# Graph neural network forward pass with edges sorted on chip

A Trainium2 kernel in raw Bass, and a series of changes to it. Each change is traced through the code, then its result is given.

The kernel ranks 206250 edges by adjacency cell: VectorE builds one-hot rows in `cell_oh`, TensorE multiplies them into PSUM banks, and VectorE's `select` reduces each bank to a slot position in `pos16`. GpSimd scatters edge records to DRAM by these positions, and `build_adjacency` turns them into dense adjacency blocks. Five graph convolutions follow; in each, TensorE's `project` fills `bank[2]` and `bank[3]`, VectorE scales them into `hs`, and `conv(k)` multiplies adjacency tiles from `a_ring4` with `hs`. Edge passes and an attention stage then use the sorted records. Every engine runs its own instruction stream, and counting semaphores such as `v_sel`, `p_rk`, `n_mm` and `n_ev` carry all the ordering between them.

## The inputs

The reference program's inputs, by name, type and shape:

~~~text
x: float32 [6250, 64]
src: int32 [206250]
dst: int32 [206250]
edge_attr_5: float32 [206250, 5]
edge_attr_64: float32 [206250, 64]
edge_weight: float32 [206250]
L0_gnn_W1: float32 [64, 64]
L0_gnn_b1: float32 [64]
L0_gnn_W2: float32 [64, 64]
L0_gnn_b2: float32 [64]
L0_gnn_W3: float32 [64, 64]
L0_gnn_b3: float32 [64]
L1_gnn_W1: float32 [64, 64]
L1_gnn_b1: float32 [64]
L1_gnn_W2: float32 [64, 64]
L1_gnn_b2: float32 [64]
L2_gnn_Wh: float32 [64, 64]
L2_gnn_bh: float32 [64]
L2_gnn_Wm: float32 [64, 64]
L2_gnn_bm: float32 [64]
L2_gnn_We: float32 [192, 64]
L2_gnn_be: float32 [64]
L2_gnn_Wl: float32 [64, 64]
L2_gnn_r1_W1: float32 [64, 64]
L2_gnn_r1_b1: float32 [64]
L2_gnn_r1_W2: float32 [64, 64]
L2_gnn_r1_b2: float32 [64]
L2_gnn_r2_W1: float32 [64, 64]
L2_gnn_r2_b1: float32 [64]
L2_gnn_r2_W2: float32 [64, 64]
L2_gnn_r2_b2: float32 [64]
L2_gnn_r3_W1: float32 [64, 64]
L2_gnn_r3_b1: float32 [64]
L2_gnn_r3_W2: float32 [64, 64]
L2_gnn_r3_b2: float32 [64]
L3_gnn_W_lin: float32 [64, 128]
L3_gnn_b_lin: float32 [128]
L3_gnn_W_edge: float32 [5, 128]
L3_gnn_b_edge: float32 [128]
L3_gnn_att: float32 [1, 2, 128]
L3_gnn_bias: float32 [64]
~~~

## The kernel

This version passes the check below. Parts that the changes do not touch are left out, as marked.

~~~python
from contextlib import ExitStack
import concourse.bass as bass
from concourse import mybir
F32 = mybir.dt.float32
BF16 = mybir.dt.bfloat16
F16 = mybir.dt.float16
I32 = mybir.dt.int32
ALU = mybir.AluOpType
ACT = mybir.ActivationFunctionType
AX = mybir.AxisListType
P = 128
D = 64
N = 6250
E = 206250
NH = -(-N // P)
NP = NH * P
LAST = N - (NH - 1) * P
U = 8
BC = 96
NB = -(-E // (P * BC))
CE = NB * BC
EP = CE * P
EI = CE // (2 * U)
PAIR = 2 * P
TMAX = (E + NH * (PAIR - 1)) // P
TT = -(-TMAX // (2 * U)) * 2 * U
TI = TT // (2 * U)
TX = TT + 2 * U
SLOTS = TT * P
PAD_LO = 200.0
RW = 72
RD = 2
NB5 = 5
HEADS = 2
LN_EPS = 1e-5
SLOPE = 0.2
BIG = 1e30
CH = 4
CHUNKS = [(c, min(CH, NH - c)) for c in range(0, NH, CH)]
NCH = len(CHUNKS)
LA = HEADS * D + HEADS * NB5 + HEADS
LAS = 160
TQ = TT // 4
PAIRS = U // 2
HI_BITS = 6
assert NH <= 1 << HI_BITS and PAIRS * HI_BITS <= 24 and TQ <= 512
PW = HEADS * D + 2 * HEADS
TAIL = LA - HEADS * D
MS, ND = 256, 512
NBS, NBD = -(-NP // MS), -(-NP // ND)
NCELL = NBS * NBD
K1 = NCELL + 1
UT = 2
NU = -(-((E + NCELL * UT * P) // (UT * P)) // 4) * 4
NUB = -(-(NU + 1) // P)
NT = NU * UT
ASLOTS = NT * P
BLK = MS // P * ND
PAD_S = 300.0
DIG = 3
QUAD = 4
assert BC % (2 * U) == 0 and BC + DIG <= P
BIGPOS = float(1 << 26)
PART = 5
FULL = NBD - 1
TAILS = [(0, 0, 13), (0, 13, 12), (1, 0, 13), (1, 13, 11)]
PARTS = FULL * PART + len(TAILS)
LASTSUB = (NP - FULL * ND) // P
assert LASTSUB == 1 and NH == 2 * NBS - 1
assert NBS == PART * 5 and FULL % 4 == 0 and PARTS % 4 == 0
TR_L2, TR_MEAN, TR_BACK, TR_ATT, TR_TAIL = 5, 6, 7, 8, 9
EV_PQ, EV_ATT, EV_TAIL = 5, 7, 8
class Chain:
    def __init__(self, eng, sem):
        self.eng, self.sem, self.n, self.base = eng, sem, 0, None
    def __call__(self, ins):
        ins.then_inc(self.sem, 1)
        self.n += 1
        self.eng.wait_ge(self.sem, self.n if self.base is None else self.base + self.n)
def build(nc, a, out):
    ctx = ExitStack()
    with ctx:
        def sb(name, shape, dt=F32):
            return ctx.enter_context(nc.sbuf_tensor(name, shape, dt))
        def sem(name):
            return ctx.enter_context(nc.semaphore(name))
        rec_a = nc.dram_tensor("rec_a", (ASLOTS, RD), F32).ap()
        unit_cell = nc.dram_tensor("unit_cell", (P, NUB), F32).ap()
        adj = nc.dram_tensor("adj", (NCELL + 4, P, BLK), F32).ap()
        rec_src = nc.dram_tensor("rec_src", (SLOTS, RW), F32).ap()
        q_table = [nc.dram_tensor(f"q_table{k}", (NP, D), F32).ap() for k in range(2)]
        aj_table = nc.dram_tensor("aj_table", (NP, HEADS), F32).ap()
        h_table = nc.dram_tensor("h_table", (NP, HEADS * D), F32).ap()
# ... lines 94 to 99 left out
        not_first = sb("not_first", [P, 1])
        arena = sb("arena", [P, 12 * CE + TT])
        col = lambda n, dt=F32: arena[:, n * CE:(n + 1) * CE].bitcast(dt)
        hi_f = [col(4), col(2)]
        lo_f = [col(5), col(3)]
        key_i = [col(1, I32), col(0, I32)]
        key_f0 = col(7)
        s_in, d_in = col(6), arena[:, 11 * CE + TT:12 * CE + TT]
        s_blk, d_blk, cell_f = col(8), col(9), col(10)
        cell_cols = arena[:, 10 * CE:11 * CE + U]
        tmp_i = col(11, I32)
        pos_a = col(1, I32)
        cell_bc = col(8)[:, 0:P * NUB]
        not_new = col(9)[:, 0:P * NUB]
        target = col(10, I32)[0:1, 0:P * NUB]
        trash = col(2)[0:1, 0:P * NUB]
        goes = col(4)[0:1, 0:P * NUB]
        mask = col(8, I32)
        scan = col(9)
        zeros = col(10)
        pos_f = col(11)
        hi_scratch = arena[0:1, 11 * CE:11 * CE + TT]
        tile_ge = arena[:, 9 * CE:9 * CE + TT]
        pos_i = [None, key_i[1]]
        tail_ring = [arena[:, r * PART * BLK:r * PART * BLK + 13 * P].rearrange("p (c x) -> p c x", c=13) for r in range(4)]
        a_ring4 = [arena[:, r * PART * BLK:(r + 1) * PART * BLK].rearrange("p (c x) -> p c x", c=PART) for r in range(4)]
        FT = [arena[0:D, n * NP:(n + 1) * NP] for n in range(3)]
        acc_a = arena[:, 0:NH * LA]
        alpha_all = arena[:, NH * LA:NH * LA + TX * HEADS]
# ... lines 129 to 171 left out
        onehot = sb("onehot", [P, 2, U, P])
        onehot_t = sb("onehot_t", [P, U * P])
        attr_t = sb("attr_t", [D, U * P])
        pay = sb("pay", [P, 2, U, RW])
        a5 = sb("a5", [P, 2, U, NB5])
        gat_flat = gat[:].rearrange("p q u d -> p (q u d)")
        oh_flat = onehot[:].rearrange("p q u l -> p (q u l)")
        oh16 = onehot[:].rearrange("p q u l -> p (q u l)").bitcast(BF16)
        bh_hi = oh16[:, 0:2 * U * NH].rearrange("p (q u h) -> p q u h", q=2, u=U)
        bh_lo = oh16[:, 2 * U * P:4 * U * P].rearrange("p (q u l) -> p q u l", q=2, u=U)
        zero_bf = sb("zero_bf", [P, ND // P * D], BF16)
        tile_iota = oh_flat[:, 0:TT]
        junk = [onehot_t[:].bitcast(BF16)[:, n * K1:(n + 1) * K1] for n in range(6)]
        junk += [gat_flat[:, 512:1024].bitcast(BF16)[:, n * K1:(n + 1) * K1] for n in range(2)]
        le_out = onehot_t[:, 0:NCELL]
        hT = attr_t[:].rearrange("d (q n) -> d q n", q=2)
        tail_t = onehot_t[0:TAIL, :].rearrange("d (q n) -> d q n", q=2)
        zed, msg = [gat[:, q].rearrange("p u d -> p (u d)")[:, U * D:2 * U * D].rearrange("p (u d) -> p u d", u=U)
                    for q in range(2)]
        row_of = lambda n, dt=F32: hs[:].rearrange("p h d -> p (h d)")[0:1, 1024 + n * K1:1024 + (n + 1) * K1].bitcast(dt)
        h16 = h[:].rearrange("p h d -> p (h d)").bitcast(BF16)
        counts = h16[:, 0:NB * K1].rearrange("p (b k) -> p b k", b=NB)
        gat16 = gat_flat.bitcast(BF16)
        block_cnt = hs[:].rearrange("p h d -> p (h d)")[0:NB, 1024 + 5 * K1:1024 + 6 * K1]
        digits = gat16[0:NB, 0:DIG * K1].rearrange("p (g k) -> p g k", g=DIG)
        base_i = gat_flat[0:NB, 2 * K1:3 * K1].bitcast(I32)
        part_i = gat_flat[0:NB, 3 * K1:4 * K1].bitcast(I32)
        acc16 = acc[:].rearrange("p h d -> p (h d)").bitcast(F16)
        cell_oh = acc16[:, 0:2 * U * K1].rearrange("p (q j k) -> p q j k", q=2, j=U)
        s_oh = acc16[:, 0:2 * UT * MS].rearrange("p (q t s) -> p q t s", q=2, t=UT)
        d_oh = acc16[:, 2 * UT * MS:2 * UT * (MS + ND)].rearrange("p (q t s) -> p q t s", q=2, t=UT)
# ... lines 203 to 208 left out
        bank = [ctx.enter_context(nc.psum_tensor(f"bank{n}", [P, 512], F32)) for n in range(8)]
        w_conv = [sb(f"w_conv{k}", [D, D]) for k in range(5)]
        b_conv = [sb(f"b_conv{k}", [P, D]) for k in range(5)]
        CONVS = ["L0_gnn_W1", "L0_gnn_W2", "L0_gnn_W3", "L1_gnn_W1", "L1_gnn_W2"]
        MLPS = ["h", "r1_1", "r1_2", "m", "r2_1", "r2_2", "r3_1", "r3_2"]
# ... lines 214 to 300 left out
        PASSES = (5, 6, 7, 8)
# ... lines 302 to 315 left out
        W_LOADS = 2 * len(CONVS) + 2 * len(MLPS) + 14
        def hold(eng, s, value):
            eng.wait_ge(s, value)
            eng.sem_inc(s_passed, 1)
        def run_ahead(eng, ahead, now, after=None):
            def group(i, q, more=True):
                now(i, q)
                if more:
                    ahead(i + q, 1 - q)
                if after:
                    after(i, q)
# ... lines 327 to 332 left out
        def buckets(eng, t, i, q):
            word = eng.value_load(hi_row[t][0:1, bass.ds(i * 2 + q, 1)], min_val=0, max_val=(1 << 24) - 1)
            return [nc.s_assert_within((word >> (HI_BITS * p)) & ((1 << HI_BITS) - 1), 0, NH - 1,
                                       skip_runtime_bounds_check_because="the chip packed bucket numbers below NH")
                    for p in range(PAIRS)]
        block = ctx.enter_context(nc.Block())
        def nodes_rows(t):
            return t.rearrange("(h l) d -> l h d", l=P)
        @block.sync
        def _(sp):
# ... lines 343 to 348 left out
            sp.wait_ge(s_fillable, 2)
            sp.dma_start(rec_a.rearrange("(p t) r -> p t r", p=P), tab_a[:, 0:NT, :]).then_inc(s_filled, 16)
            sp.dma_start(rec_src.rearrange("(p g u) r -> p g (u r)", p=P, u=U),
                         pay[:, 0].rearrange("p u r -> p (u r)").unsqueeze(1).to_broadcast([P, TT // U, U * RW]))\
                .then_inc(s_filled, 16)
            sp.wait_ge(v_digits, 1)
            for g in range(DIG):
                sp.dma_start(counts[BC + g:BC + g + 1, :, :].rearrange("o b k -> o (b k)"), digits[:, g, :]).then_inc(d_digits, 16)
            sp.wait_ge(v_cellu, 1)
            sp.dma_start(unit_cell, cell_u[:]).then_inc(d_cellu, 16)
# ... lines 359 to 361 left out
            for q in range(2):
                sp.wait_ge(d_scat[0][q], EI * 16 * U)
            sp.dma_start(tab_a[:, 0:NT, :], rec_a.rearrange("(p t) r -> p t r", p=P)).then_inc(d_taba, 16)
            sp.wait_ge(v_target, 1)
            for r in range(4):
# ... lines 367 to 378 left out
            for k in range(5):
# ... lines 380 to 386 left out
                for n, (half, s0, m) in enumerate(TAILS):
                    sp.wait_ge(e_part, k * PARTS + FULL * PART + n + 1)
                    sp.dma_start(tail_ring[n][:, 0:m], by_dst[:, FULL, s0:s0 + m, half * ND:half * ND + P]).then_inc(d_adj[n], 16)
            def store_table(stage_, table, tile):
                sp.wait_ge(n_ev, NCH * (stage_ + 1))
                sp.dma_start(nodes_rows(table), tile).then_inc(d_table, 16)
            rec = rec_src.rearrange("(p t) r -> p t r", p=P)
            def load_pay(k, i, q):
                sp.dma_start(pay[:, q], rec[:, bass.ds(i * (2 * U) + q * U, U), :]).then_inc(d_pay[k][q], 16)
# ... lines 396 to 404 left out
            for k in range(2):
                store_table(EV_PQ + k, q_table[k], acc[:])
                load_all_pay(k)
            sp.wait_ge(n_ev, NCH * (EV_ATT + 1))
            sp.dma_start(nodes_rows(h_table), proj[:, :, 0:HEADS * D]).then_inc(d_table, 16)
            sp.dma_start(nodes_rows(aj_table), proj[:, :, HEADS * D + HEADS:PW]).then_inc(d_table, 16)
# ... lines 411 to 417 left out
        def _(pool):
# ... lines 419 to 421 left out
            nc.gpsimd.iota(iota_lo[:], [[1, P]], base=0, channel_multiplier=0,
                           allow_small_or_imprecise_dtypes=True).then_inc(s_const, 1)
            nc.gpsimd.iota(iota_hi[:], [[1, NH]], base=0, channel_multiplier=0,
                           allow_small_or_imprecise_dtypes=True).then_inc(s_const, 1)
            nc.gpsimd.iota(iota16[:], [[1, ND]], base=0, channel_multiplier=0,
                           allow_small_or_imprecise_dtypes=True).then_inc(s_const, 1)
            nc.gpsimd.iota(unit_no[:], [[1, NUB]], base=0, channel_multiplier=NUB,
                           allow_small_or_imprecise_dtypes=True).then_inc(s_const, 1)
            pool.wait_ge(s_const, 6)
            nc.gpsimd.affine_select(out=ident[:], in_=ident[:], compare_op=ALU.not_equal, fill=1.0,
                                    base=0, pattern=[[-1, P]], channel_multiplier=1).then_inc(s_const, 1)
            nc.gpsimd.affine_select(out=tri[:], in_=ones[:], compare_op=ALU.is_gt, fill=0.0,
                                    base=0, pattern=[[1, P]], channel_multiplier=-1).then_inc(s_const, 1)
            pool.wait_ge(p_blocks, 1)
            nc.gpsimd.iota(tile_iota, [[1, TT]], base=0, channel_multiplier=0,
                           allow_small_or_imprecise_dtypes=True).then_inc(s_tiles, 1)
            pool.wait_ge(s_filled, 32)
            for key, table in ((0, rec_a), (1, rec_src)):
                with pool.Fori(0, EI) as i:
                    for q in range(2):
                        hold(pool, a_ring[key], i * 2 + (q + 1))
                        for u in range(U):
                            src = gat64[q][:, u, 0:RD] if key == 0 else pay[:, q, u, :]
                            nc.gpsimd.indirect_dma_start(
                                table, bass.IndirectOffsetOnAxis(ring_i[:, q, u:u + 1], 0), src, None,
                                bounds_check=(SLOTS if key else ASLOTS) - 1, oob_is_err=False).then_inc(d_scat[key][q], 16)
                for q in range(2):
                    pool.wait_ge(d_scat[key][q], EI * 16 * U)
# ... lines 450 to 463 left out
        def _(act):
            def load(dst, src):
                act.dma_start(dst, src).then_inc(s_w, 16)
                loads[0] += 1
# ... lines 468 to 493 left out
            def fill_pair(i, q):
                cols = bass.ds(i * (2 * U) + q * U, U)
                act.copy(ring_i[:, q, :], pos_a[:, cols])
                act.copy(gat64[q][:, :, 0], s_in[:, cols])
                act.copy(gat64[q][:, :, 1], d_in[:, cols]).then_inc(a_ring[0], 1)
# ... lines 499 to 509 left out
            def load_attr(i, q):
                g = i * (2 * U) + q * U
                act.dma_start(pay[:, q, :, 8:RW], at64[:, bass.ds(g, U), :]).then_inc(d_attr[q], 16)
                act.dma_start(a5[:, q], at5[:, bass.ds(g, U), :]).then_inc(d_attr[q], 16)
# ... lines 514 to 534 left out
            def root(n):
                act.wait_ge(dve_ln, n + 1)
                act.activation(stat[:], stat2[:], ACT.Sqrt).then_inc(act_ln, 1)
# ... lines 538 to 543 left out
            with act.Fori(0, NB) as b:
                hold(act, p_cnt, b * (BC // U) + (BC // U + 2))
                act.copy(counts[0:BC, bass.ds(b, 1), :], bank[0][0:BC, 0:K1].unsqueeze(1)).then_inc(a_cnt, 1)
            fill_pairs()
            root(0)
# ... lines 549 to 572 left out
                def silu(i, q):
                    hold(act, e_z[k], i * 2 + (q + 1))
                    act.activation(msg[:], zed[:], ACT.Silu).then_inc(e_fn[k], 1)
# ... lines 576 to 588 left out
            with act.Fori(0, TI) as i:
                for q in range(2):
                    hold(act, e_tr[2], i * 2 + (q + 1))
                    act.copy(onehot_t[:, 0:512], bank[0][:])
                    act.copy(onehot_t[:, 512:1024], bank[1][:]).then_inc(e_cp[2], 1)
            def copies(i, q):
                hold(act, e_tr[3], i * 2 + (q + 1))
                act.copy(onehot_t[:, 0:512], bank[0][:])
                act.copy(onehot_t[:, 512:1024], bank[1][:]).then_inc(e_cp[3], 1)
            def exps(i, q):
                hold(act, e_z[3], i * 2 + (q + 1))
                act.activation(ex[:], sc6[:], ACT.Exp).then_inc(e_fn[3], 1)
# ... lines 601 to 603 left out
        def _(pe):
# ... lines 605 to 607 left out
            with pe.Fori(0, NB) as b:
                pe.wait_ge(a_cnt, b + 1)
                for g in range(BC // U):
                    pe.wait_ge(v_chot, b * (BC // U) + (g + 1))
                    for j in range(U):
                        c = g * U + j
                        last = mm(bank[0][0:BC, 0:K1], one_col[:, BC - 1 - c:2 * BC - 1 - c], cell_oh[:, g % 2, j, :],
                                  start=c == 0, stop=c == BC - 1)
                    last.then_inc(p_cnt, 1)
            pe.wait_ge(a_cnt, NB + 1)
            for b in range(NB):
                last = mm(bank[1][0:NB, 0:K1], one_col[0:BC, BC - 1 - b:BC - 1 - b + NB], counts[0:BC, b, :],
                          start=b == 0, stop=b == NB - 1)
            last.then_inc(p_blocks, 1)
            pe.wait_ge(v_blocks, 1)
            mm(bank[2][0:1, 0:K1], ones[0:NB, 0:1], block_cnt, start=True, stop=True).then_inc(p_total, 1)
            pe.wait_ge(v_start, 1)
            mm(bank[3][0:NB, 0:K1], tri[0:NB, 0:NB], block_cnt, start=True, stop=False)
            mm(bank[3][0:NB, 0:K1], ones[0:1, 0:NB], start_pos[:], start=False, stop=True).then_inc(p_bases, 1)
            pe.wait_ge(d_digits, 16 * DIG)
            with pe.Fori(0, NB) as b:
                with pe.Fori(0, BC // (2 * U)) as n:
                    for c in range(2 * U):
                        j, q = c % U, c // U
                        if j == 0:
                            pe.wait_ge(v_coh, b * (BC // U) + n * 2 + (q + 1))
                        if c % QUAD == 0:
                            pe.wait_ge(v_sel, b * (BC // QUAD) + n * (2 * U // QUAD) + (c // QUAD + 1))
                        mm(bank[j][:, 0:K1], tri16[:], cell_oh[:, q, j, :], start=True, stop=False)
                        last = mm(bank[j][:, 0:K1],
                                  earlier[0:BC + DIG, bass.ds(n * (2 * U) + c, 1)].to_broadcast([BC + DIG, P]),
                                  counts[0:BC + DIG, bass.ds(b, 1), :].rearrange("p o k -> p (o k)"), start=False, stop=True)
                        if c % QUAD == QUAD - 1:
                            last.then_inc(p_rk, 1)
            pe.wait_ge(v_sel, CE // QUAD + 2)
            for key in (1,):
                pe.wait_ge(v_l[2 * key], NH)
                mm(bank[0][:, 0:NH], tri[:], cnt[:], start=True, stop=True)
                mm(bank[1][:, 0:NH], ones[:], cnt[:], start=True, stop=True).then_inc(p_base, 1)
                pe.wait_ge(v_base, 1)
                for j in range(4):
                    last = mm(bank[2 + j][0:1, 0:TQ], not_first[0:NH, :], tile_ge[0:NH, j * TQ:(j + 1) * TQ],
                              start=True, stop=True)
                last.then_inc(p_hi, 1)
            for key in range(2):
                mm(bank[6][0:NH, 0:P], zero_bf[:, 0:NH], zero_bf[:, 0:P], start=True, stop=False)
                with pe.Fori(0, EI) as i:
                    for q in range(2):
                        g = i * 2 + (q + 2 * EI * key)
# ... lines 657 to 664 left out
                nc.tensor.transpose(bank[7][:, 0:NH], hist_sb[:], ident[0:NH, 0:NH]).then_inc(p_deg, 1)
            mm(bank[0][:, 0:K1], ones[0:1, :], start_u[:], start=True, stop=True).then_inc(p_units, 1)
            pe.wait_ge(s_w, 16 * W_LOADS)
            def transposes(tr, wait_h, src=h, width=D):
                def chunk(c):
                    c0_, n = CHUNKS[c]
                    if c == 0:
                        pe.wait_ge(v_h, wait_h)
                    if c >= 2:
                        pe.wait_ge(n_cp, NCH * tr + c - 1)
                    for j in range(n):
                        last = nc.tensor.transpose(bank[c % 2][0:width, j * P:(j + 1) * P], src[:, c0_ + j, :], ident[:])
                    last.then_inc(n_tr, 1)
                return chunk
            def project(ev, lhs, weights, width, tr=None, chunk=None):
                if chunk:
                    chunk(0)
                for c, (_, n) in enumerate(CHUNKS):
                    if chunk:
                        if c + 1 < NCH:
                            chunk(c + 1)
                        pe.wait_ge(n_cp, NCH * tr + c + 1)
                    if c >= 2:
                        pe.wait_ge(n_ev, NCH * ev + c - 1)
                    for j in range(n):
                        b, o = bank[2 + c % 2], j * width
                        if o + width > 512:
                            b, o = bank[4 + c % 2], 0
                        last = mm(b[:, o:o + width], lhs(c, j), weights, start=True, stop=True)
                    last.then_inc(n_mm, 1)
            def conv(k):
                def tile(slot, cell, half, b):
                    return a_ring4[slot][:, cell, half * ND + b * P:half * ND + (b + 1) * P]
                with pe.Fori(0, FULL // 4) as i:
                    for c in range(4):
                        pe.wait_ge(v_chunk, i * 4 + (k * NBD + c + 1))
                        sums = bank[6 + c % 2][:, 0:ND // P * D]
                        mm(sums, zero_bf[:, 0:P], zero_bf[:], start=True, stop=False)
                        for n in range(c * PART, (c + 1) * PART):
                            pe.wait_ge(d_adj[n % 4], i * (PART * 16) + (k * (PARTS // 4) + n // 4 + 1) * 16)
                            for cell in range(PART):
                                for half in range(2):
                                    m = (n % PART * PART + cell) * 2 + half
                                    for b in range(ND // P if m < NH else 0):
                                        last = mm(sums[:, b * D:(b + 1) * D], tile(n % 4, cell, half, b), hs[:, m, :],
                                                  start=False, stop=False)
                            if n < (c + 1) * PART - 1:
                                last.then_inc(e_part, 1)
                        mm(sums, zero_bf[:, 0:P], zero_bf[:], start=False, stop=True).then_inc(e_part, 1)
                pe.wait_ge(v_chunk, k * NBD + FULL + 1)
                for n, (half, s0, cells) in enumerate(TAILS):
                    pe.wait_ge(d_adj[n], (k + 1) * (PARTS // 4) * 16)
                    for cell in range(cells):
                        last = mm(bank[6][:, 0:D], tail_ring[n][:, cell, :], hs[:, (s0 + cell) * 2 + half, :],
                                  start=n == 0 and cell == 0, stop=n == len(TAILS) - 1 and cell == cells - 1)
                    last.then_inc(e_part, 1)
            def build_adjacency():
                with pe.Fori(0, NU // 2) as i:
                    for q in range(2):
                        pe.wait_ge(v_uoh, i * 2 + (q + 1))
                        pe.wait_ge(v_unit, i * 2 + (q + 1))
                        for half in range(2):
                            for t in range(UT):
                                last = mm(bank[2 * q + half][:, 0:ND], s_oh[:, q, t, half * P:(half + 1) * P], d_oh[:, q, t, :],
                                          start=t == 0, stop=t == UT - 1)
                        last.then_inc(p_unit, 1)
            pe.sem_inc(p_unit, 1)
            pe.sem_inc(e_part, 4)
            for k in range(5):
                project(k, lambda c, j: hT[:, c % 2, j * P:(j + 1) * P], w_conv[k][:], D,
                        tr=k, chunk=transposes(k, k + 1))
                pe.wait_ge(n_ev, NCH * (k + 1))
                if k == 0:
                    build_adjacency()
                conv(k)
            chunk = transposes(TR_L2, 6)
            for c in range(NCH):
                chunk(c)
            def layer_pe(j, m, src, ready, value):
                pe.wait_ge(ready, value)
                for c, (c0_, n) in enumerate(CHUNKS):
                    if c >= 2:
                        pe.wait_ge(f_act, NCH * j + c - 1)
                    mm(bank[2 + c % 2][0:D, 0:n * P], w_mlp[m][:], src[:, c0_ * P:(c0_ + n) * P],
                       start=True, stop=True).then_inc(f_mm, 1)
            def propagate(k):
                e = 5 + k
# ... lines 752 to 776 left out
            def ft(c, j):
                return FT[1][:, (c * CH + j) * P:(c * CH + j + 1) * P]
# ... lines 779 to 804 left out
            def onehot_transposes(k, q):
                for u in range(U):
                    last = nc.tensor.transpose(bank[u // 4][:, u % 4 * P:(u % 4 + 1) * P], onehot[:, q, u, :], ident[:])
                last.then_inc(e_tr[k], 1)
# ... lines 809 to 815 left out
            def score_transposes(i, q):
                pe.wait_ge(e_oh[7], i * 2 + (q + 1))
                onehot_transposes(2, q)
# ... lines 819 to 826 left out
            def sum_transposes(i, q):
                pe.wait_ge(e_oh[8], i * 2 + (q + 1))
                onehot_transposes(3, q)
# ... lines 830 to 841 left out
        def _(dve):
            v = nc.vector
            do = Chain(dve, v_ch)
            def wide(ap, width):
                return ap.unsqueeze(2).to_broadcast([P, ap.shape[1], width])
# ... lines 847 to 861 left out
            for key, shift, blk, inside in ((1, 8, s_blk, s_in), (0, 9, d_blk, d_in)):
                do(v.tensor_scalar(tmp_i, key_i[key], shift, None, ALU.arith_shift_right))
                do(v.tensor_copy(blk, tmp_i))
                do(v.tensor_scalar(tmp_i, key_i[key], (1 << shift) - 1, None, ALU.bitwise_and))
                do(v.tensor_copy(inside, tmp_i))
            do(v.scalar_tensor_tensor(cell_f, s_blk, float(NBD), d_blk, ALU.mult, ALU.add))
            do(v.tensor_scalar(cell_f, cell_f, float(NCELL), None, ALU.min))
            do(v.tensor_copy(tri16[:], tri[:]))
            do(v.memset(one_col[:], 0.0))
            do(v.memset(one_col[:, BC - 1:BC], 1.0))
            do(v.tensor_copy(earlier[:], tri[:, 0:BC]))
            do(v.memset(earlier[BC:BC + DIG, :], 1.0))
            def cell_hot(b, n, q):
                for j in range(U):
                    last = v.tensor_scalar(cell_oh[:, q % 2, j, :], iota16[:, 0:K1],
                                           cell_cols[:, bass.ds(b * BC + n * (2 * U) + (q * U + j), 1)], None, ALU.is_equal)
                last.then_inc(v_coh, 1)
            def rank_cells():
                dve.sem_inc(p_cnt, 2)
                with dve.Fori(0, NB) as b:
                    for g in range(BC // U):
                        dve.wait_ge(p_cnt, b * (BC // U) + (g + 1))
                        for j in range(U):
                            last = v.tensor_scalar(cell_oh[:, g % 2, j, :], iota16[:, 0:K1],
                                                   cell_f[:, bass.ds(b * BC + (g * U + j), 1)], None, ALU.is_equal)
                        last.then_inc(v_chot, 1)
                dve.wait_ge(p_blocks, 1)
                v.tensor_copy(block_cnt, bank[1][0:NB, 0:K1]).then_inc(v_blocks, 1)
                total, n_units, units_f, units_inc, zero_row = row_of(0), row_of(1, I32), row_of(2), row_of(3), row_of(4)
                do(v.memset(zero_row, 0.0))
                dve.wait_ge(p_total, 1)
                do(v.tensor_scalar(total, bank[2][0:1, 0:K1], float(UT * P - 1), None, ALU.add))
                do(v.tensor_copy(n_units, total))
                do(v.tensor_scalar(n_units, n_units, 8, None, ALU.arith_shift_right))
                do(v.tensor_scalar(units_f, n_units, 1.0, None, ALU.max))
                do(v.tensor_tensor_scan(units_inc, units_f, zero_row, 0.0, ALU.add, ALU.add))
                do(v.tensor_tensor(start_u[:], units_inc, units_f, ALU.subtract))
                do(v.memset(start_pos[:], BIGPOS))
                v.tensor_scalar(start_pos[:, 0:NCELL], start_u[:, 0:NCELL], float(UT * P), None, ALU.mult).then_inc(v_start, 1)
                dve.wait_ge(p_bases, 1)
                do(v.tensor_copy(base_i, bank[3][0:NB, 0:K1]))
                do(v.tensor_scalar(part_i, base_i, 255, None, ALU.bitwise_and))
                do(v.tensor_copy(digits[:, 0, :], part_i))
                do(v.tensor_scalar(base_i, base_i, 8, None, ALU.arith_shift_right))
                do(v.tensor_scalar(part_i, base_i, 255, None, ALU.bitwise_and))
                do(v.tensor_scalar(digits[:, 1, :], part_i, 256.0, None, ALU.mult))
                do(v.tensor_scalar(base_i, base_i, 8, None, ALU.arith_shift_right))
                v.tensor_scalar(digits[:, 2, :], base_i, 65536.0, None, ALU.mult).then_inc(v_digits, 1)
                def select(b, n, q):
                    for j in range(U):
                        quad = b * (BC // QUAD) + n * (2 * U // QUAD) + ((q * U + j) // QUAD + 1)
                        if j % QUAD == 0:
                            dve.wait_ge(p_rk, quad)
                            dve.wait_ge(v_sel, quad)
                        last = v.tensor_tensor_reduce(junk[j], bank[j][:, 0:K1], cell_oh[:, q, j, :], 1.0, 0.0, ALU.mult, ALU.add,
                                                      accum_out=pos16[:, q * U + j:q * U + j + 1])
                        if j % QUAD == QUAD - 1:
                            last.then_inc(v_sel, 1)
                def places(b, n):
                    dve.wait_ge(v_sel, b * (BC // QUAD) + n * (2 * U // QUAD) + (2 * U // QUAD + 2))
                    steps(v.tensor_copy(pos16_i[:], pos16[:]))
                    steps(v.tensor_scalar(pos16_p[:], pos16_i[:], P - 1, None, ALU.bitwise_and))
                    steps(v.tensor_scalar(pos16_i[:], pos16_i[:], 7, None, ALU.arith_shift_right))
                    v.scalar_tensor_tensor(pos_a[:, bass.ds(b * BC + n * (2 * U), 2 * U)], pos16_p[:], float(NT), pos16_i[:],
                                           ALU.mult, ALU.add).then_inc(v_posa, 1)
                dve.sem_inc(v_sel, 2)
                steps = Chain(dve, v_l[0])
                cell_hot(0, 0, 0)
                with dve.Fori(0, NB) as b:
                    with dve.Fori(0, BC // (2 * U)) as n:
                        steps.base, steps.n = b * (BC // (2 * U) * 3) + n * 3, 0
                        for q in range(2):
                            dve.wait_ge(v_sel, b * (BC // QUAD) + n * (2 * U // QUAD) + (q * U // QUAD + 2))
                            cell_hot(b, n, q + 1)
                            select(b, n, q)
                        places(b, n)
            def rank(key):
                steps = Chain(dve, v_l[2 * key])
                with dve.Fori(0, NH) as b:
                    steps.base, steps.n = b, 0
                    steps(v.tensor_scalar(scan, hi_f[key], iota_hi[:, bass.ds(b, 1)], 0.0, ALU.is_equal, ALU.add,
                                          accum_out=cnt[:, bass.ds(b, 1)]))
                dve.wait_ge(p_base, 1)
                before, total = bank[0][:, 0:NH], bank[1][:, 0:NH]
                do(v.tensor_scalar(tiles_f[:], total, float(PAIR - 1), None, ALU.add))
                do(v.tensor_copy(tiles_i[:], tiles_f[:]))
                do(v.tensor_scalar(tiles_i[:], tiles_i[:], 8, None, ALU.arith_shift_right))
                do(v.tensor_scalar(tiles_f[:], tiles_i[:], 2.0, None, ALU.mult))
                do(v.tensor_tensor_scan(tiles_inc[:], tiles_f[:], zeros_nh[:], 0.0, ALU.add, ALU.add))
                do(v.tensor_tensor(first_tile[:], tiles_inc[:], tiles_f[:], ALU.subtract))
                do(v.scalar_tensor_tensor(start[:], first_tile[:], float(P), before, ALU.mult, ALU.add))
                do(v.tensor_scalar(start[:], start[:], -1.0, None, ALU.add))
                dve.wait_ge(s_tiles, 1)
                do(v.tensor_tensor(diag[0:NH, :], first_tile[0:NH, :], ident[0:NH, 0:NH], ALU.mult))
                do(v.tensor_reduce(bcol[0:NH, :], diag[0:NH, :], AX.X, ALU.add))
                v.tensor_scalar(tile_ge[0:NH, :], tile_iota[0:NH, :], bcol[0:NH, 0:1], None, ALU.is_ge)\
                    .then_inc(v_base, 1)
                dve.wait_ge(p_hi, 1)
                for j in range(4):
                    do(v.tensor_copy(hi_scratch[:, j * TQ:(j + 1) * TQ], bank[2 + j][0:1, 0:TQ]))
                by_group = hi_scratch.rearrange("o (g u) -> o g u", u=U)
                word = by_group[:, :, U - 1]
                for p in range(PAIRS - 2, -1, -1):
                    do(v.scalar_tensor_tensor(word, word, float(1 << HI_BITS), by_group[:, :, 2 * p], ALU.mult, ALU.add))
                do(v.tensor_copy(hi_row[key][:], word))
                do(v.memset(zeros, 0.0))
                do(v.memset(pos_f, float(P * P * TT)))
                steps = Chain(dve, v_l[2 * key + 1])
                with dve.Fori(0, NH) as b:
                    steps.base, steps.n = b * 3, 0
                    steps(v.tensor_scalar(mask, hi_f[key], iota_hi[:, bass.ds(b, 1)], None, ALU.is_equal))
                    steps(v.tensor_tensor_scan(scan, mask, zeros, start[:, bass.ds(b, 1)], ALU.add, ALU.add))
                    dve.sem_inc(s_passed, 1)
                    steps(v.copy_predicated(pos_f, mask, scan))
                do(v.tensor_copy(mask, pos_f))
                do(v.tensor_scalar(scan.bitcast(I32), mask, P - 1, None, ALU.bitwise_and))
                do(v.tensor_scalar(mask, mask, 7, None, ALU.arith_shift_right))
                v.scalar_tensor_tensor(pos_i[key], scan.bitcast(I32), float(TT), mask, ALU.mult, ALU.add)\
                    .then_inc(v_pos, 1)
            rank_cells()
            rank(1)
            def histogram(key):
                base = 2 * EI * key
                def group(i, q):
# ... lines 986 to 988 left out
                    v.tensor_tensor(bh_lo[:, q], iota_lo[:].unsqueeze(1).to_broadcast([P, U, P]),
                                    wide(lo_f[key][:, cols], P), ALU.is_equal).then_inc(v_oh, 1)
                for q in range(2):
                    if base:
                        dve.wait_ge(p_hist, base + q - 1)
                    group(0, q)
                with dve.Fori(1, EI) as i:
                    for q in range(2):
                        dve.wait_ge(p_hist, i * 2 + (base + q - 1))
                        group(i, q)
                dve.wait_ge(p_hist_end, key + 1)
                v.tensor_copy(hist_sb[:], bank[6][0:NH, 0:P]).then_inc(v_hist, 1)
                dve.wait_ge(p_deg, key + 1)
                do(v.tensor_copy(degree[key][:], bank[7][:, 0:NH]))
            def map_units():
                dve.wait_ge(p_units, 1)
                for b in range(NUB):
                    do(v.tensor_scalar(le_out, bank[0][:, 0:NCELL], unit_no[:, b:b + 1], 0.0, ALU.is_le, ALU.add,
                                       accum_out=cell_u[:, b:b + 1]))
                v.tensor_scalar(cell_u[:], cell_u[:], -1.0, None, ALU.add).then_inc(v_cellu, 1)
                dve.wait_ge(d_cellu, 32)
                do(v.memset(not_new[:, 0:1], 0.0))
                do(v.tensor_tensor(not_new[:, 1:NU], cell_bc[:, 1:NU], cell_bc[:, 0:NU - 1], ALU.is_equal))
                do(v.memset(cell_bc[0:1, NU:NU + 1], -1.0))
                for r in range(4):
                    do(v.memset(trash[:, 0:NU].rearrange("o (g r) -> o g r", r=4)[:, :, r], float(NCELL + r)))
                do(v.tensor_tensor(goes[:, 0:NU], cell_bc[0:1, 0:NU], cell_bc[0:1, 1:NU + 1], ALU.not_equal))
                do(v.tensor_tensor(cell_bc[0:1, 0:NU], cell_bc[0:1, 0:NU], trash[:, 0:NU], ALU.subtract))
                do(v.tensor_tensor(cell_bc[0:1, 0:NU], cell_bc[0:1, 0:NU], goes[:, 0:NU], ALU.mult))
                do(v.tensor_tensor(cell_bc[0:1, 0:NU], cell_bc[0:1, 0:NU], trash[:, 0:NU], ALU.add))
                v.tensor_copy(target[:, 0:NU], cell_bc[0:1, 0:NU]).then_inc(v_target, 1)
# ... lines 1020 to 1038 left out
            def feed_indices(k, t, i, q):
                g = i * (2 * U) + q * U
                v.tensor_copy(ring_i[:, q, :], tabs[t][:, bass.ds(g, U), 0]).then_inc(e_idx[k], 1)
            def feed_onehot(k, t, i, q):
                g = i * (2 * U) + q * U
                v.tensor_tensor(onehot[:, q], iota_lo[:].unsqueeze(1).to_broadcast([P, U, P]),
                                wide(tabs[t][:, bass.ds(g, U), 1], P), ALU.is_equal).then_inc(e_oh[k], 1)
            def edge_pass(k, t, sums, width, product=None):
                for q in range(2):
# ... lines 1048 to 1090 left out
            def build_adjacency():
                do(v.memset(stage[3], 0.0))
                dve.sem_inc(v_unit, 2)
                dve.wait_ge(d_taba, 16)
                unit_hot(0, 0)
                with dve.Fori(0, NU // 4) as i:
                    for r in range(4):
                        q = r % 2
                        dve.wait_ge(p_unit, i * 4 + (r + 1))
                        unit_hot(i, r + 1)
                        dve.wait_ge(p_unit, i * 4 + (r + 2))
                        dve.wait_ge(d_cell[r], i * 16 + 16)
                        dve.wait_ge(v_unit, i * 4 + (r + 2))
                        for half in range(2):
                            cols = slice(half * ND, (half + 1) * ND)
                            last = v.scalar_tensor_tensor(stage[r][:, cols], stage[(r + 3) % 4][:, cols],
                                                          not_new[:, bass.ds(i * 4 + r, 1)], bank[2 * q + half][:, 0:ND],
                                                          ALU.mult, ALU.add)
                        last.then_inc(v_unit, 1)
            dve.sem_inc(v_chunk, 2)
            for k in range(5):
                for c, (c0_, n) in enumerate(CHUNKS):
                    dve.wait_ge(n_mm, NCH * k + c + 1)
                    v.tensor_tensor(hs[:, c0_:c0_ + n, :],
                                    bank[2 + c % 2][:, 0:n * D].rearrange("p (h d) -> p h d", d=D),
                                    wide(dinv[:, c0_:c0_ + n], D), ALU.mult).then_inc(n_ev, 1)
                if k == 0:
                    build_adjacency()
                    do(v.memset(tabs[1][:, TT:TX, 0], 0.0))
                    do(v.memset(tabs[1][:, TT:TX, 1], PAD_LO))
                dve.wait_ge(n_ev, NCH * (k + 1))
                with dve.Fori(0, FULL // 4) as i:
                    for c in range(4):
# ... lines 1124 to 1138 left out
            def propagate(k):
                if k:
                    dve.wait_ge(d_table, 16)
                for c, (c0_, n) in enumerate(CHUNKS):
                    dve.wait_ge(n_mm, NCH * (EV_PQ + k) + c + 1)
                    pq = bank[2 + c % 2][:, 0:n * 2 * D].rearrange("p (h d) -> p h d", d=2 * D)
                    do(v.tensor_tensor(hs[:, c0_:c0_ + n, :], pq[:, :, 0:D],
                                       be_bc[:].unsqueeze(1).to_broadcast([P, n, D]), ALU.add))
                    v.tensor_copy(acc[:, c0_:c0_ + n, :], pq[:, :, D:2 * D]).then_inc(n_ev, 1)
                if k == 1:
                    for c, (c0_, n) in enumerate(CHUNKS):
# ... lines 1150 to 1186 left out
            for c, (c0_, n) in enumerate(CHUNKS):
# ... lines 1188 to 1192 left out
                if n > 3:
                    do(last)
                    last = v.tensor_tensor(proj[:, c0_ + 3, :], bank[4 + c % 2][:, 0:PW], b_ha[:], ALU.add)
                last.then_inc(n_ev, 1)
            dve.wait_ge(n_ev, NCH * (EV_ATT + 1))
            do(v.tensor_copy(ai_tab.rearrange("p (h t) -> p h t", t=HEADS), proj[:, :, HEADS * D:HEADS * D + HEADS]))
            do(v.memset(smax, -BIG))
            SC = 8
# ... lines 1201 to 1239 left out
            ST = 3
# ... lines 1241 to 1273 left out
            for c, (c0_, n) in enumerate(CHUNKS):
                dve.wait_ge(n_mm, NCH * EV_TAIL + c + 1)
                xs = x[:, c0_:c0_ + n, :]
                v.tensor_tensor(xs, xs, bank[2 + c % 2][:, 0:n * D].rearrange("p (h d) -> p h d", d=D), ALU.add)\
                    .then_inc(n_ev, 1)
            dve.wait_ge(n_ev, NCH * (EV_TAIL + 1))
            v.tensor_tensor(x[:], x[:], bias_bc[:].unsqueeze(1).to_broadcast([P, NH, D]), ALU.add).then_inc(v_h, 1)
def kernel(**inputs):
    import numpy as np
# ... lines 1283 to 1286 left out
    for name, value in inputs.items():
# ... lines 1288 to 1295 left out
        aps[name] = nc.dram_tensor("in_" + name, v.shape, mybir.dt.from_np(v.dtype), kind="ExternalInput").ap()
    out = nc.dram_tensor("out", (N, D), F32, kind="ExternalOutput").ap()
# ... lines 1298 to 1300 left out
~~~

## The check

Each version is built for the chip and then run in the instruction-level simulator with its race detector on. The run must end, and the outputs must be finite and agree with the reference within bounds. A version can fail by a data race (a PSUM bank conflict among them), a semaphore race, a deadlock, NaN or inf, wrong values, a read of memory that it has not written, or a refusal by the build. The simulator fills memory that was never written with NaN and refuses most reads of bytes that still belong to an earlier tile.

## Change 1, to the kernel above

~~~diff
--- before.py
+++ after.py
@@ -1003,7 +1003,7 @@
             def map_units():
                 dve.wait_ge(p_units, 1)
                 for b in range(NUB):
-                    do(v.tensor_scalar(le_out, bank[0][:, 0:NCELL], unit_no[:, b:b + 1], 0.0, ALU.is_le, ALU.add,
+                    do(v.tensor_scalar(junk[0][:, 0:NCELL], bank[0][:, 0:NCELL], unit_no[:, b:b + 1], 0.0, ALU.is_le, ALU.add,
                                        accum_out=cell_u[:, b:b + 1]))
                 v.tensor_scalar(cell_u[:], cell_u[:], -1.0, None, ALU.add).then_inc(v_cellu, 1)
                 dve.wait_ge(d_cellu, 32)
~~~

The `tensor_scalar` in `map_units` now writes its elementwise result to the first `NCELL` columns of the BF16 view `junk[0]` instead of the F32 view `le_out`. Two things are to be checked: whether `accum_out` still leaves the exact count in `cell_u` when the elementwise output is BF16, and whether every other access to those bytes of `onehot_t` is ordered against these writes.

`ALU.is_le` yields 0 or 1, and both are exact in BF16. Each of the nine trips (`NUB` is 9) sums `NCELL` = 325 such terms into one column of `cell_u`. The Trainium skill's page "VectorE: DVE Perf Modes" states that the engine computes in FP32 and that an accumulator output leaves by its own accumulator read. BF16 falls only on the elementwise copy, so a count of at most 325 is exact.

`junk[0][:, 0:NCELL]` starts where `le_out` starts and covers bytes 0 to 649 of each `onehot_t` row, inside the 1300 bytes of the F32 write. The earlier writers there are the reduces of `select`. The last `places` waits for `v_sel` at 384 + 20 + 6 = 410, the seed 2 plus all 408 quads, so they are done. Each new write goes through `do`, which waits for its completion before the next. The instruction keeps its place and its wait while its bytes shrink, so no new pair of accesses arises.

Verdict: it passes the check.

Result: the version passed the check.

## Change 2, to the kernel above

~~~diff
--- before.py
+++ after.py
@@ -626,20 +626,14 @@
             mm(bank[3][0:NB, 0:K1], ones[0:1, 0:NB], start_pos[:], start=False, stop=True).then_inc(p_bases, 1)
             pe.wait_ge(d_digits, 16 * DIG)
             with pe.Fori(0, NB) as b:
-                with pe.Fori(0, BC // (2 * U)) as n:
-                    for c in range(2 * U):
-                        j, q = c % U, c // U
-                        if j == 0:
-                            pe.wait_ge(v_coh, b * (BC // U) + n * 2 + (q + 1))
-                        if c % QUAD == 0:
-                            pe.wait_ge(v_sel, b * (BC // QUAD) + n * (2 * U // QUAD) + (c // QUAD + 1))
-                        mm(bank[j][:, 0:K1], tri16[:], cell_oh[:, q, j, :], start=True, stop=False)
-                        last = mm(bank[j][:, 0:K1],
-                                  earlier[0:BC + DIG, bass.ds(n * (2 * U) + c, 1)].to_broadcast([BC + DIG, P]),
-                                  counts[0:BC + DIG, bass.ds(b, 1), :].rearrange("p o k -> p (o k)"), start=False, stop=True)
-                        if c % QUAD == QUAD - 1:
-                            last.then_inc(p_rk, 1)
-            pe.wait_ge(v_sel, CE // QUAD + 2)
+                for c in range(BC):
+                    j, q = c % U, c // U % 2
+                    pe.wait_ge(v_coh, b * BC + (c + 1))
+                    pe.wait_ge(v_sel, b * BC + (c + 1))
+                    mm(bank[j][:, 0:K1], tri16[:], cell_oh[:, q, j, :], start=True, stop=False)
+                    mm(bank[j][:, 0:K1], earlier[0:BC + DIG, c:c + 1].to_broadcast([BC + DIG, P]),
+                       counts[0:BC + DIG, bass.ds(b, 1), :].rearrange("p o k -> p (o k)"), start=False, stop=True).then_inc(p_rk, 1)
+            pe.wait_ge(v_sel, CE + U)
             for key in (1,):
                 pe.wait_ge(v_l[2 * key], NH)
                 mm(bank[0][:, 0:NH], tri[:], cnt[:], start=True, stop=True)
~~~

The TensorE ranking loop is unrolled over `BC` columns and waits on `v_coh` and `v_sel` and increments `p_rk` once per column, while the VectorE code stays as it was. Two things are to be checked: whether the increments by `cell_hot` and `select` reach the values TensorE waits for, and whether `select`'s `p_rk` thresholds still imply that the banks it reads are complete.

`cell_hot` raises `v_coh` once per eight columns, 1 + 17·12 = 205 in all, and `select` raises `v_sel` once per four, 408 above the seed 2. TensorE now asks for up to 1632 and 1640. The counts fall short as early as `select(0, 0, 1)`: before `j = 4` VectorE needs `p_rk` at 4, while TensorE's column 3 needs `v_coh` at 4 and only three `cell_hot` calls have been made. That circle is a second fault.

`select` waits only where `j % QUAD == 0`, so the wait for `p_rk` at 1 must stand for four banks, yet column 0 alone now raises it to 1. `cell_hot(0, 0, 1)` has put `v_coh` at 2 and the seed holds `v_sel` at 2, so TensorE proceeds to column 1 and writes `bank[1]`. VectorE runs `j = 1` with no further wait and reads `bank[1]`. Nothing orders the two, and the Trainium skill's page "PSUM — Partial Sum Buffer" makes that a bank collision. It lies in the first `select`, one group before the circle, so it is met first.

Verdict: it fails with a data race.

Result: the version failed with a data race.

~~~text
PsumBankConflict: PSUM bank conflict (core 0): DVE READ(bank1) and the earlier PE WRITE(bank1) both use PSUM bank 1, partitions 0-31, and nothing orders them: the earlier instruction is PE instruction #1656 and engine DVE is only synchronized with PE instructions through #1654. Two engines may not access one 2048-byte PSUM bank within the same 32-partition quadrant at the same time, reads included and whether or not their bytes overlap (here partitions 0-127 on PE and 0-127 on DVE): the bank is one single-ported RAM per partition and the hardware does not arbitrate. On trn2 the NEFF runs to completion and NRT reports TRAINIUM_NC_ERROR_TYPE_PSUM_COLLISION (NRT_EXEC_COMPLETED_WITH_ERR, code 1004), a colliding read can return corrupted data and a colliding Activation or DVE write is mostly dropped; measured for every pairing of a PE write, an Activation read or write and a DVE read or write in one block, clean across quadrants and across banks. Order the two with a semaphore wait, or put them on different banks. (neuron-cc's scheduler fences such pairs, in a pass concourse does not run; Tile serializes the accesses to each PSUM bank.)
[cut]
~~~

## Change 3, on top of change 1

~~~diff
--- before.py
+++ after.py
@@ -181,9 +181,7 @@
         bh_lo = oh16[:, 2 * U * P:4 * U * P].rearrange("p (q u l) -> p q u l", q=2, u=U)
         zero_bf = sb("zero_bf", [P, ND // P * D], BF16)
         tile_iota = oh_flat[:, 0:TT]
-        junk = [onehot_t[:].bitcast(BF16)[:, n * K1:(n + 1) * K1] for n in range(6)]
-        junk += [gat_flat[:, 512:1024].bitcast(BF16)[:, n * K1:(n + 1) * K1] for n in range(2)]
-        le_out = onehot_t[:, 0:NCELL]
+        junk = [onehot_t[:, n * ND:n * ND + K1] for n in range(2)]
         hT = attr_t[:].rearrange("d (q n) -> d q n", q=2)
         tail_t = onehot_t[0:TAIL, :].rearrange("d (q n) -> d q n", q=2)
         zed, msg = [gat[:, q].rearrange("p u d -> p (u d)")[:, U * D:2 * U * D].rearrange("p (u d) -> p u d", u=U)
@@ -626,20 +624,14 @@
             mm(bank[3][0:NB, 0:K1], ones[0:1, 0:NB], start_pos[:], start=False, stop=True).then_inc(p_bases, 1)
             pe.wait_ge(d_digits, 16 * DIG)
             with pe.Fori(0, NB) as b:
-                with pe.Fori(0, BC // (2 * U)) as n:
-                    for c in range(2 * U):
-                        j, q = c % U, c // U
-                        if j == 0:
-                            pe.wait_ge(v_coh, b * (BC // U) + n * 2 + (q + 1))
-                        if c % QUAD == 0:
-                            pe.wait_ge(v_sel, b * (BC // QUAD) + n * (2 * U // QUAD) + (c // QUAD + 1))
-                        mm(bank[j][:, 0:K1], tri16[:], cell_oh[:, q, j, :], start=True, stop=False)
-                        last = mm(bank[j][:, 0:K1],
-                                  earlier[0:BC + DIG, bass.ds(n * (2 * U) + c, 1)].to_broadcast([BC + DIG, P]),
-                                  counts[0:BC + DIG, bass.ds(b, 1), :].rearrange("p o k -> p (o k)"), start=False, stop=True)
-                        if c % QUAD == QUAD - 1:
-                            last.then_inc(p_rk, 1)
-            pe.wait_ge(v_sel, CE // QUAD + 2)
+                for c in range(BC):
+                    j, q = c % U, c // U % 2
+                    pe.wait_ge(v_coh, b * BC + (c + 1))
+                    pe.wait_ge(v_sel, b * BC + (c + 1))
+                    mm(bank[j][:, 0:K1], tri16[:], cell_oh[:, q, j, :], start=True, stop=False)
+                    mm(bank[j][:, 0:K1], earlier[0:BC + DIG, c:c + 1].to_broadcast([BC + DIG, P]),
+                       counts[0:BC + DIG, bass.ds(b, 1), :].rearrange("p o k -> p (o k)"), start=False, stop=True).then_inc(p_rk, 1)
+            pe.wait_ge(v_sel, CE + U)
             for key in (1,):
                 pe.wait_ge(v_l[2 * key], NH)
                 mm(bank[0][:, 0:NH], tri[:], cnt[:], start=True, stop=True)
@@ -871,11 +863,10 @@
             do(v.memset(one_col[:, BC - 1:BC], 1.0))
             do(v.tensor_copy(earlier[:], tri[:, 0:BC]))
             do(v.memset(earlier[BC:BC + DIG, :], 1.0))
-            def cell_hot(b, n, q):
+            def cell_hot(b, g, s):
                 for j in range(U):
-                    last = v.tensor_scalar(cell_oh[:, q % 2, j, :], iota16[:, 0:K1],
-                                           cell_cols[:, bass.ds(b * BC + n * (2 * U) + (q * U + j), 1)], None, ALU.is_equal)
-                last.then_inc(v_coh, 1)
+                    v.tensor_scalar(cell_oh[:, g % 2, j, :], iota16[:, 0:K1], cell_cols[:, bass.ds(b * BC + (g * U + j), 1)],
+                                    None, ALU.is_equal).then_inc(s, 1)
             def rank_cells():
                 dve.sem_inc(p_cnt, 2)
                 with dve.Fori(0, NB) as b:
@@ -907,34 +898,32 @@
                 do(v.tensor_scalar(digits[:, 1, :], part_i, 256.0, None, ALU.mult))
                 do(v.tensor_scalar(base_i, base_i, 8, None, ALU.arith_shift_right))
                 v.tensor_scalar(digits[:, 2, :], base_i, 65536.0, None, ALU.mult).then_inc(v_digits, 1)
-                def select(b, n, q):
+                def select(b, g):
                     for j in range(U):
-                        quad = b * (BC // QUAD) + n * (2 * U // QUAD) + ((q * U + j) // QUAD + 1)
-                        if j % QUAD == 0:
-                            dve.wait_ge(p_rk, quad)
-                            dve.wait_ge(v_sel, quad)
-                        last = v.tensor_tensor_reduce(junk[j], bank[j][:, 0:K1], cell_oh[:, q, j, :], 1.0, 0.0, ALU.mult, ALU.add,
-                                                      accum_out=pos16[:, q * U + j:q * U + j + 1])
-                        if j % QUAD == QUAD - 1:
-                            last.then_inc(v_sel, 1)
-                def places(b, n):
-                    dve.wait_ge(v_sel, b * (BC // QUAD) + n * (2 * U // QUAD) + (2 * U // QUAD + 2))
+                        c = g * U + j
+                        dve.wait_ge(p_rk, b * BC + (c + 1))
+                        dve.wait_ge(v_sel, b * BC + (c + U - 1))
+                        v.tensor_tensor_reduce(junk[j % 2], bank[j][:, 0:K1], cell_oh[:, g % 2, j, :], 1.0, 0.0,
+                                               ALU.mult, ALU.add, accum_out=pos16[:, c % (2 * U):c % (2 * U) + 1])\
+                            .then_inc(v_sel, 1)
+                def places(b, g):
+                    dve.wait_ge(v_sel, b * BC + (g * U + 2 * U))
                     steps(v.tensor_copy(pos16_i[:], pos16[:]))
                     steps(v.tensor_scalar(pos16_p[:], pos16_i[:], P - 1, None, ALU.bitwise_and))
                     steps(v.tensor_scalar(pos16_i[:], pos16_i[:], 7, None, ALU.arith_shift_right))
-                    v.scalar_tensor_tensor(pos_a[:, bass.ds(b * BC + n * (2 * U), 2 * U)], pos16_p[:], float(NT), pos16_i[:],
+                    v.scalar_tensor_tensor(pos_a[:, bass.ds(b * BC + (g - 1) * U, 2 * U)], pos16_p[:], float(NT), pos16_i[:],
                                            ALU.mult, ALU.add).then_inc(v_posa, 1)
-                dve.sem_inc(v_sel, 2)
+                dve.sem_inc(v_sel, U)
                 steps = Chain(dve, v_l[0])
-                cell_hot(0, 0, 0)
+                cell_hot(0, 0, v_coh)
                 with dve.Fori(0, NB) as b:
-                    with dve.Fori(0, BC // (2 * U)) as n:
-                        steps.base, steps.n = b * (BC // (2 * U) * 3) + n * 3, 0
-                        for q in range(2):
-                            dve.wait_ge(v_sel, b * (BC // QUAD) + n * (2 * U // QUAD) + (q * U // QUAD + 2))
-                            cell_hot(b, n, q + 1)
-                            select(b, n, q)
-                        places(b, n)
+                    steps.base, steps.n = b * (BC // U // 2 * 3), 0
+                    for g in range(BC // U):
+                        dve.wait_ge(v_sel, b * BC + (g * U + U))
+                        cell_hot(b, g + 1, v_coh)
+                        select(b, g)
+                        if g % 2:
+                            places(b, g)
             def rank(key):
                 steps = Chain(dve, v_l[2 * key])
                 with dve.Fori(0, NH) as b:
~~~

The ranking loops on TensorE and VectorE now signal `v_coh`, `p_rk` and `v_sel` per column, and `junk` becomes two F32 slices of `onehot_t`, with `le_out` removed. Two things are to be checked: whether every wait on these semaphores matches the per-column counts and the seed `U`, and whether each reuse of `junk`, `cell_oh` and `pos16` follows the completion of its earlier accesses.

`cell_hot` raises `v_coh` by 8 per group, each matmul pair raises `p_rk` by 1, each reduce raises `v_sel` by 1, and `dve.sem_inc(v_sel, U)` seeds 8. TensorE's column c waits for `v_sel` at 96b + c + 1, which less the seed is every reduce through column c − 8, the last reader of `bank[j]`. `select` waits for `p_rk` at 96b + c + 1, so column c's pair is complete. `CE + U` = 1640 equals 8 + 17·96. Group g + 1's one-hots are issued before `select(b, g)`, so no wait of TensorE on `v_coh` closes a circle.

For `junk[j % 2]`, 96b + c + 7 less the seed covers column c − 2, the slice's last user; the slices, columns 0–325 and 512–837, are disjoint. Before `cell_hot(b, g + 1)` the wait covers all reduces through group g − 1, each itself behind TensorE's read of that half. `places` waits for 96b + 8g + 16, so all sixteen `pos16` columns are written, and `steps` completes the copy to `pos16_i` before the next reduce.

Verdict: it passes the check.

Result: the version passed the check.

## Change 4, on top of change 3

~~~diff
--- before.py
+++ after.py
@@ -58,7 +58,6 @@
 BLK = MS // P * ND
 PAD_S = 300.0
 DIG = 3
-QUAD = 4
 assert BC % (2 * U) == 0 and BC + DIG <= P
 BIGPOS = float(1 << 26)
 PART = 5
@@ -181,7 +180,9 @@
         bh_lo = oh16[:, 2 * U * P:4 * U * P].rearrange("p (q u l) -> p q u l", q=2, u=U)
         zero_bf = sb("zero_bf", [P, ND // P * D], BF16)
         tile_iota = oh_flat[:, 0:TT]
-        junk = [onehot_t[:, n * ND:n * ND + K1] for n in range(2)]
+        junk = [onehot_t[:].bitcast(BF16)[:, n * K1:(n + 1) * K1] for n in range(6)]
+        junk += [gat_flat[:, 512:1024].bitcast(BF16)[:, n * K1:(n + 1) * K1] for n in range(2)]
+        le_out = onehot_t[:, 0:NCELL]
         hT = attr_t[:].rearrange("d (q n) -> d q n", q=2)
         tail_t = onehot_t[0:TAIL, :].rearrange("d (q n) -> d q n", q=2)
         zed, msg = [gat[:, q].rearrange("p u d -> p (u d)")[:, U * D:2 * U * D].rearrange("p (u d) -> p u d", u=U)
~~~

The change deletes the constant `QUAD`, makes `junk` eight BF16 slices of `onehot_t` and `gat_flat` again, and restores the name `le_out`. Two things are to be checked: whether the `accum_out` values in `pos16` and `cell_u` stay exact with BF16 elementwise outputs in `junk`, and whether no remaining expression refers to `QUAD`.

A reduce in `select` multiplies a bank by a `cell_oh` row that is 1 in one column and 0 elsewhere, so its sum is one position. Real edges stay below `ASLOTS` = 289792, under 2^24. `map_units` sums at most 325 ones. The Trainium skill's page "VectorE: DVE Perf Modes" gives FP32 internal arithmetic and an accumulator handed out by its own read, so BF16 rounding touches only `junk`, and the real edges' `pos16` and `cell_u` stay exact.

`select` indexes `junk[j % 2]`, now bytes 0–651 and 652–1303 of `onehot_t`, which are disjoint and together fill exactly the old `junk[0]`. The wait for `v_sel` at 96b + c + `U` − 1, less the seed `U`, shows column c − 2 finished before its slice is rewritten.

In the version it starts from, TensorE's loop counts `c` in `range(BC)` and ends with `pe.wait_ge(v_sel, CE + U)`. `select`, `places` and the loop that calls them use `BC`, `U` and `g`, and the assert beside the constant names `BC`, `U`, `DIG` and `P`. None of these lines, which cover every printed use the name had, evaluates `QUAD`.

Verdict: it passes the check.

Result: the version passed the check.

## Change 5, on top of change 3

~~~diff
--- before.py
+++ after.py
@@ -58,7 +58,6 @@
 BLK = MS // P * ND
 PAD_S = 300.0
 DIG = 3
-QUAD = 4
 assert BC % (2 * U) == 0 and BC + DIG <= P
 BIGPOS = float(1 << 26)
 PART = 5
@@ -113,7 +112,7 @@
         not_new = col(9)[:, 0:P * NUB]
         target = col(10, I32)[0:1, 0:P * NUB]
         trash = col(2)[0:1, 0:P * NUB]
-        goes = col(4)[0:1, 0:P * NUB]
+        goes = col(3)[0:1, 0:P * NUB]
         mask = col(8, I32)
         scan = col(9)
         zeros = col(10)
@@ -725,7 +724,6 @@
             for k in range(5):
                 project(k, lambda c, j: hT[:, c % 2, j * P:(j + 1) * P], w_conv[k][:], D,
                         tr=k, chunk=transposes(k, k + 1))
-                pe.wait_ge(n_ev, NCH * (k + 1))
                 if k == 0:
                     build_adjacency()
                 conv(k)
~~~

The change deletes `QUAD`, moves `goes` to `col(3)` of `arena`, and removes TensorE's `n_ev` wait between `project` and `conv(k)`. Two things are to be checked: whether every reader of `lo_f[1]` has finished before `map_units` writes `goes`, and whether the remaining waits order all VectorE writes of `hs` for pass `k` before the matmuls of `conv(k)` read them.

`histogram` reads `lo_f[1]` for `bh_lo`. `map_units` starts behind `dve.wait_ge(p_units, 1)`, and TensorE issues the matmul that raises `p_units` after key 1's `p_deg` transpose of `hist_sb`, the result of that histogram. So this read is over before `goes` is written.

`CHUNKS` has 13 entries. VectorE writes `hs` chunk by chunk and raises `n_ev` once for each. In `project`, the last wait on `n_ev`, at c = 12, asks for 13k + 11, which covers chunks 0 to 10, that is `hs` rows 0 to 43. In pass 0 `build_adjacency` still follows, behind semaphores that VectorE raises after its `hs` writes. In pass 1 `conv(1)` comes directly. Its first `v_chunk` wait is for 14, which less the seed 2 is 12 drains of pass 0, and `d_adj` counts adjacency loads. Neither depends on this pass's `hs`. With n = 4, cell = 2, half = 0 the row index `m` is 44, the first row of chunk 11. TensorE reads it with no order against VectorE's write: a race.

Verdict: it fails with a data race.

Result: the version failed with a data race.

~~~text
RaceCondition: Single-core race (core 0)
READ(hs) without proper synchronization with prior op WRITE(hs) which is DVE instruction #14930, but this READ is only synchronized with DVE instructions through #14929.
Prior Instruction I-13770 : DVE TensorTensor wait:S[n_mm]>=25 out=[dt.float32@hs_set+2816:[[3136, 128], [1, 256]]] in=[dt.float32@bank3_set:[[512, 128], [1, 256]], dt.float32@dinv_set+44:[[49, 128], [1, 4], [0, 64]]] op=AluOpType.mult  update:S[n_ev]++1
Current Instruction I-4809 :  PE Matmult out=[dt.float32@bank6_set:[[512, 128], [1, 64]]] in=[dt.float32@hs_set+2816:[[3136, 128], [1, 64]], dt.float32@arena_set+2048:[[21296, 128], [1, 128]]] start_tensor_calc=False stop_tensor_calc=False tile_size=(128, 128) tile_position=(0, 0) 
~~~

## Change 6, to the kernel above

~~~diff
--- before.py
+++ after.py
@@ -733,7 +733,6 @@
             for k in range(5):
                 project(k, lambda c, j: hT[:, c % 2, j * P:(j + 1) * P], w_conv[k][:], D,
                         tr=k, chunk=transposes(k, k + 1))
-                pe.wait_ge(n_ev, NCH * (k + 1))
                 if k == 0:
                     build_adjacency()
                 conv(k)
~~~

The change removes TensorE's wait on `n_ev` between `project` and the calls of `build_adjacency` and `conv(k)`. Two things are to be checked: whether VectorE has finished reading `bank[2]` and `bank[3]` before `build_adjacency` writes them, and whether the waits on `v_chunk` and `d_adj` order all writes of `hs` for pass `k` before `conv(k)` reads it.

In pass 0 VectorE drains `bank[2]` and `bank[3]` into `hs`, then enters its own `build_adjacency`, where `do(v.memset(stage[3], 0.0))` waits for completion before `dve.sem_inc(v_unit, 2)`. TensorE's first unit waits for `v_unit` at 1 and its second, the first to write `bank[2]` and `bank[3]`, for 2. VectorE's queue is a strict FIFO, so the drains are over and this place holds.

For k ≥ 1 nothing stands between `project` and `conv(k)`. The last `n_ev` wait inside `project` is at c = 12, for 13k + 11, so chunks 11 and 12 (`hs` rows 44 to 48) are not covered. `conv(1)` opens with `v_chunk` at 14; less the seed 2, that is 12 drains of pass 0's sums. `d_adj` counts adjacency DMAs, paced by TensorE's `e_part`. Within c = 0 the index `m` climbs to 44 at n = 4, cell = 2, half = 0. That matmul reads `hs[:, 44, :]` while VectorE's chunk 11, released only by `n_mm` at 25, may still be writing it. This is a race.

Verdict: it fails with a data race.

Result: the version failed with a data race.

~~~text
RaceCondition: Single-core race (core 0)
READ(hs) without proper synchronization with prior op WRITE(hs) which is DVE instruction #14930, but this READ is only synchronized with DVE instructions through #14929.
Prior Instruction I-12248 : DVE TensorTensor wait:S[n_mm]>=25 out=[dt.float32@hs_set+2816:[[3136, 128], [1, 256]]] in=[dt.float32@bank3_set:[[512, 128], [1, 256]], dt.float32@dinv_set+44:[[49, 128], [1, 4], [0, 64]]] op=AluOpType.mult  update:S[n_ev]++1
Current Instruction I-4396 :  PE Matmult out=[dt.float32@bank6_set:[[512, 128], [1, 64]]] in=[dt.float32@hs_set+2816:[[3136, 128], [1, 64]], dt.float32@arena_set+2048:[[21296, 128], [1, 128]]] start_tensor_calc=False stop_tensor_calc=False tile_size=(128, 128) tile_position=(0, 0) 
~~~
